# A change to a kernel

A Trainium2 kernel in raw Bass. Each change is traced through the code before it is run; then its result is given, and at the end why.

## The inputs

From the reference program:

~~~python
kernel_name = 'mk_gnn_preln_d2_gnn_r8_a7d9f8'
~~~

The reference program's inputs, by name, type and shape:

~~~text
x: float32 [12500, 32]
src: int32 [400000]
dst: int32 [400000]
edge_attr_16: float32 [400000, 16]
edge_weight: float32 [400000]
L0_gnn_W_bond: float32 [16, 1024]
L0_gnn_b_bond: float32 [1024]
L0_gnn_W_ih: float32 [96, 32]
L0_gnn_W_hh: float32 [96, 32]
L0_gnn_b_ih: float32 [96]
L0_gnn_b_hh: float32 [96]
~~~

## The kernel

This version passes the check below. Parts that the changes do not touch are left out, as marked.

~~~python
from contextlib import ExitStack
import concourse.bass as bass
from concourse import mybir
F32 = mybir.dt.float32
BF16 = mybir.dt.bfloat16
I32 = mybir.dt.int32
ALU = mybir.AluOpType
ACT = mybir.ActivationFunctionType
AX = mybir.AxisListType
P = 128
STEPS = 4
CH = 4
NQ = 4
QP = P // NQ
CPT = QP // CH
# ... lines 16 to 18 left out
J3 = P // CPT
GI = 4
GB = 7
BIG = 1 << 23
EPS = 1e-5
W_ONE, W_DST, W_WEIGHT, W_POS_D, W_LO_D, W3 = 16, 17, 18, 19, 20, 21
K1 = 17
def up(a, b):
    return -(-a // b) * b
class Chain:
    def __init__(self, engine, sem, base=0):
        self.engine, self.sem, self.base, self.n = engine, sem, base, 0
    def __call__(self, instruction):
        instruction.then_inc(self.sem, 1)
        self.n += 1
        self.engine.wait_ge(self.sem, self.base + self.n)
# ... lines 35 to 48 left out
def gnn_program(nc, x, src, dst, attr, weight, w_bond, b_bond, w_ih, w_hh, b_ih, b_hh, out):
    N, D = x.shape
# ... lines 51 to 53 left out
    HB = up(N, P) // P
    HG = up(HB, GB)
    NG = HG // GB
    T1 = E // P
    IT1 = T1 // J1
    T2 = up(T1 + HB, 2 * J2)
    IT2 = T2 // J2
    T3 = up(-(-(E + N * (CH - 1)) // P), 2 * GI * J3)
    IT3 = T3 // J3
    QS = T3 * QP
    QC = QS // CH
    NCH = NQ * QC
    FULL = N // P
    REST = N - FULL * P
    NT = J3 * CPT
    NGR = IT3 // GI
    GW = GI * NT
    assert T3 * P < BIG and T2 * P < BIG and HB <= P and HB * D <= 7 * 512 and NT == P and T2 % 4 == 0
    r3 = nc.dram_tensor("edges_by_node", [T3 * P, W3], F32).ap()
    m2 = nc.dram_tensor("messages_by_bucket", [T2 * P, D + 1], F32).ap()
    st = nc.dram_tensor("chunk_sums", [NCH, D], F32).ap()
    ht = nc.dram_tensor("h_table", [HG * P, D], F32).ap()
    gx = nc.dram_tensor("g_by_chunk", [NCH, D], F32).ap()
    gs = nc.dram_tensor("g_of_every_chunk", [NCH, D], F32).ap()
    flags = nc.dram_tensor("carry_flags", [NCH, 1], F32).ap()
    outer = ExitStack()
    with outer:
        def sem(name):
            return outer.enter_context(nc.semaphore(name))
        def alloc(stack):
            def sb(name, shape, dt=F32):
                return stack.enter_context(nc.sbuf_tensor(name, shape, dt))
            def pb(name, shape, dt=F32):
                return stack.enter_context(nc.psum_tensor(name, shape, dt))
            return sb, pb
        sb, _ = alloc(outer)
        iota_b = sb("iota_b", [P, P], BF16)
        iota1_b = sb("iota1_b", [P, P], BF16)
        iota1_f = sb("iota1_f", [P, P])
        part_f = sb("part_f", [P, 1])
# ... lines 94 to 103 left out
        pack_d = sb("pack_d", [1, T2 // 4], I32)
# ... lines 105 to 113 left out
        def hold(engine):
            engine.sem_inc(s_seen, 1)
        def hi_registers(eng, pack, word):
            w = eng.value_load(pack[0:1, bass.ds(word, 1)], min_val=0, max_val=(1 << 28) - 1)
# ... lines 118 to 120 left out
        with ExitStack() as sort:
# ... lines 122 to 127 left out
            def onehots(eng, out, key, width):
                n = out.shape[1]
                return eng.tensor_tensor(out, iota_b[:, 0:width].unsqueeze(1).broadcast_to([P, n, width]),
                                         key.unsqueeze(2).broadcast_to([P, n, width]), ALU.is_equal)
            def of(keys, it):
                return keys[:, bass.ds(it, 1), :].rearrange("p a u -> p (a u)")
# ... lines 134 to 144 left out
            with ExitStack() as c1:
# ... lines 146 to 164 left out
                def _(sp):
# ... lines 166 to 170 left out
                    for table in (r3, m2, gx):
# ... lines 172 to 187 left out
                def _(dve):
                    ch = Chain(dve, s_cv, steps_v[0])
# ... lines 190 to 192 left out
                    ch(dve.tensor_copy(part_f[:], part_i[:]))
                    ch(dve.tensor_scalar(iota1_f[:], iota_f[:], 1.0, None, ALU.add))
                    ch(dve.tensor_scalar(ident_f[:], iota_f[:], part_f[:, 0:1], None, ALU.is_equal))
                    ch(dve.tensor_copy(ident_b[:], ident_f[:]))
                    ch(dve.tensor_scalar(before_f[:], iota_f[:], part_f[:, 0:1], None, ALU.is_gt))
                    ch(dve.tensor_copy(before_b[:], before_f[:]))
                    ch(dve.tensor_scalar(after_b[:], iota_f[:], part_f[:, 0:1], None, ALU.is_lt))
                    ch(dve.tensor_scalar(rest_b[:], iota_f[:], part_f[:, 0:1], None, ALU.is_le))
# ... lines 201 to 215 left out
                    def build(it, b, i):
                        dve.wait_ge(s_cnt, it + 1)
                        st_ = Chain(dve, s_cv, it * 3 + base)
# ... lines 219 to 230 left out
                def _(act):
                    act.wait_ge(s_split, 2)
                    def build(it, b, i):
# ... lines 234 to 237 left out
                        for u in range(J1):
                            last = act.activation(dist[:, u, :], iota_b[:], ACT.Abs, bias=neg[b][:, u:u + 1], scale=1.0)
                        last.then_inc(s_dist, 1)
# ... lines 241 to 244 left out
                def _(pe):
# ... lines 246 to 249 left out
                    def count(it, b, i):
                        pe.wait_ge(s_oh_v, it + 1)
                        pe.wait_ge(s_oh_a, it + 1)
                        for u in range(J1):
                            pe.matmul(pnode_s[:, 0:HB], oh_s[b][:, u, :], oh_hs[b][:, u, :], start=False, stop=False, skip_group_check=True)
                            last = pe.matmul(pnode_d[:, 0:HB], oh_d[b][:, u, :], oh_hd[b][:, u, :], start=False, stop=False, skip_group_check=True)
                        last.then_inc(s_cnt, 1)
# ... lines 257 to 263 left out
            with ExitStack() as c2:
                sb, pb = alloc(c2)
                tile_i = sb("tile_i", [P, T2], I32)
                tile_f = sb("tile_f", [P, T2])
                at_or_after = sb("at_or_after", [P, T2])
                hi_t = sb("bucket_of_tile", [P, T2])
# ... lines 270 to 272 left out
                first = sb("first_chunk", [P, HB])
# ... lines 274 to 277 left out
                spans_of = [(a, min(512, T2 - a)) for a in range(0, T2, 512)]
# ... lines 279 to 281 left out
                def _(pool):
                    pool.iota(tile_i[:], [[1, T2]], base=0, channel_multiplier=0).then_inc(s_io2, 1)
                @block.vector
                def _(dve):
                    ch = Chain(dve, s_cv, steps_v[0])
                    one = ones_f[:, 0:1].broadcast_to([P, HB])
# ... lines 288 to 293 left out
                    ch(dve.tensor_scalar(ni[:], ps[:, 0:HB], float(P - 1), None, ALU.add))
                    ch(dve.tensor_scalar(ni[:], ni[:], 7, None, ALU.logical_shift_right))
                    ch(dve.tensor_copy(t1[:], ni[:]))
                    ch(dve.tensor_tensor_scan(starts[:], one, t1[:], 0.0, ALU.mult, ALU.add))
# ... lines 298 to 300 left out
                    ch(dve.tensor_scalar(starts[:], starts[:], float(P), None, ALU.mult))
# ... lines 302 to 304 left out
                    for a, m in spans_of:
                        product(ps[:, 0:m], ones_f[0:HB, :], at_or_after[0:HB, a:a + m])
                        ch(dve.tensor_scalar(hi_t[:, a:a + m], ps[:, 0:m], -1.0, None, ALU.add))
# ... lines 308 to 314 left out
                    ch(dve.tensor_scalar(ni[:], nd, float(CH - 1), None, ALU.add))
# ... lines 316 to 319 left out
                    ch(dve.tensor_tensor_scan(first[:], one, colsum[:], 0.0, ALU.mult, ALU.add))
                    ch(dve.tensor_tensor(first[:], first[:], colsum[:], ALU.subtract))
                    product(ps[:, 0:HB], before_f[:], nchunk[:])
                    ch(dve.tensor_tensor(first[:], first[:], ps[:, 0:HB], ALU.add))
                    ch(dve.tensor_scalar(slots[:], first[:], float(CH), None, ALU.mult))
# ... lines 325 to 328 left out
                    ch(dve.tensor_tensor(t1[:], first[:], nchunk[:], ALU.add))
                    ch(dve.tensor_scalar(t1[:], t1[:], -1.0, 0.0, ALU.add, ALU.max))
                    ch(dve.tensor_copy(last_chunk[:, 0:HB], t1[:]))
                    for q in range(NQ - 1):
                        sp_ = spans[:, q, 0:HB]
                        ch(dve.scalar_tensor_tensor(out=sp_, in0=t1[:], scalar=float(QC * (q + 1)), in1=has_edges[:, 0:HB],
                                                    op0=ALU.is_ge, op1=ALU.mult))
                        ch(dve.scalar_tensor_tensor(out=sp_, in0=first[:], scalar=float(QC * (q + 1)), in1=sp_,
                                                    op0=ALU.is_lt, op1=ALU.mult))
                    ch(dve.tensor_scalar(t1[:], has_edges[:, 0:HB], -float(BIG), float(BIG), ALU.mult, ALU.add))
                    ch(dve.tensor_tensor(t1[:], t1[:], first[:], ALU.add))
# ... lines 340 to 371 left out
            with ExitStack() as c3:
# ... lines 373 to 403 left out
                LS = QP.bit_length() - 1
                L3 = J3.bit_length() - 1
# ... lines 406 to 409 left out
                def _(sp):
                    def load(it, b, i):
                        sp.wait_ge(s_row, it + 1)
                        e = bass.ds(it * (P * J1), P * J1)
# ... lines 414 to 418 left out
                def _(pe):
                    pe.matmul(nextf[:, 0:HB], ident_f[:], slots[:], start=True, stop=False, skip_group_check=True)
                    pe.matmul(nextb[:, 0:HB], ident_f[:], starts[:], start=True, stop=False, skip_group_check=True).then_inc(s_init, 1)
                    def body(it, b, i):
                        def turn(u):
# ... lines 424 to 426 left out
                            if u == 0:
                                hold(pe)
# ... lines 429 to 454 left out
                def _(act):
# ... lines 456 to 470 left out
                    def body(it, b, i):
# ... lines 472 to 495 left out
                        act.add(row[b][:, :, W_LO_D], of(lo_d, it), 1.0).then_inc(s_row, 1)
                    pairs(act, IT1, body)
                @block.vector
                def _(dve):
                    KP = 18
                    AHEAD = 3
                    c0 = Chain(dve, s_v3)
                    c0(dve.memset(row[0][:, :, W_ONE], 1.0))
                    c0(dve.memset(row[1][:, :, W_ONE], 1.0))
                    for u in range(J1):
                        c0(dve.tensor_scalar(row_of[:, u, :], part_f[0:2 * J1, 0:1].broadcast_to([2 * J1, P]), float(u), float(P),
                                             ALU.is_equal, ALU.mult))
                        c0(dve.scalar_tensor_tensor(out=row_of[:, u, :], in0=part_f[0:2 * J1, 0:1].broadcast_to([2 * J1, P]),
                                                    scalar=float(u + J1), in1=row_of[:, u, :], op0=ALU.is_equal, op1=ALU.add))
# ... lines 510 to 514 left out
                    def take_keys(it, b):
# ... lines 516 to 520 left out
                        dve.scalar_tensor_tensor(out=key_f[b][:, 2, :], in0=key_f[b][:, 1, :], scalar=float(P), in1=key_f[b][:, 0, :],
                                                 op0=ALU.mult, op1=ALU.add).then_inc(s_kv, 1)
# ... lines 523 to 526 left out
                    def place_r3_a(ch, b):
                        ch(dve.tensor_tensor(slot[:], look[b][:], rep_[b][:], ALU.add))
                        ch(dve.tensor_scalar(quarter[:], slot[:], float(QS), None, ALU.is_ge))
                        for q in (2, 3):
                            ch(dve.scalar_tensor_tensor(out=quarter[:], in0=slot[:], scalar=float(q * QS), in1=quarter[:],
                                                        op0=ALU.is_ge, op1=ALU.add))
                        ch(dve.scalar_tensor_tensor(out=si[:], in0=quarter[:], scalar=-float(QS), in1=slot[:],
                                                    op0=ALU.mult, op1=ALU.add))
                    def place_r3_b(ch, b):
                        ch(dve.tensor_scalar(ti[:], si[:], LS, J3 - 1, ALU.logical_shift_right, ALU.bitwise_and))
                        ch(dve.tensor_copy(slot[:], ti[:]))
                        ch(dve.scalar_tensor_tensor(out=quarter[:], in0=quarter[:], scalar=float(QP * J3), in1=slot[:],
                                                    op0=ALU.mult, op1=ALU.add))
                    def place_r3_c(ch, b):
                        ch(dve.tensor_scalar(ti[:], si[:], QP - 1, L3, ALU.bitwise_and, ALU.logical_shift_left))
# ... lines 542 to 544 left out
                        ch(dve.tensor_tensor(place[b][:], slot[:], quarter[:], ALU.add))
# ... lines 546 to 566 left out
                    def body(it, b, i, first):
                        ch = Chain(dve, s_v3, (it - 1) * KP + base) if not first else None
                        for u in range(J1):
                            t, k = it * J1 + u, ring(b, u)
                            dve.wait_ge(s_bx, t + 1)
                            dve.tensor_tensor_reduce(out=junk[:], in0=nextb[:, 0:HB], in1=o_bd[b][:, u, :], scale=1.0, scalar=0.0,
                                                     op0=ALU.mult, op1=ALU.add, accum_out=bpos[b][:, u:u + 1]).then_inc(s_bxr, 1)
                            dve.wait_ge(s_same, t + 1)
                            dve.scalar_tensor_tensor(out=psame[k][:, 0:P], in0=psame[k][:, 0:P], scalar=key_f[b][:, 2, u:u + 1],
                                                     in1=after_b[:], op0=ALU.is_equal, op1=ALU.mult,
# ... lines 577 to 584 left out
                            dve.tensor_tensor_reduce(out=plook[k][:, 0:HB], in0=plook[k][:, 0:HB], in1=o_hi[b][:, u, :],
                                                     scale=1.0, scalar=0.0, op0=ALU.mult, op1=ALU.add,
                                                     accum_out=look[b][:, u:u + 1]).then_inc(s_lr, 1)
                            if not first and u % 4 == 2 and u // 4 < len(stages):
                                place_stage(u // 4, ch, it - 1, 1 - b, i + b - 1)
                        assert first or ch.n == KP, ch.n
                    pairs_after_first(dve, IT1, body)
                    last = IT1 - 1
                    ch = Chain(dve, s_v3, last * KP + base)
                    for n in range(len(stages)):
                        place_stage(n, ch, last, last % 2, last // 2)
                @block.gpsimd
                def _(pool):
                    for h in range(HB):
                        pool.indirect_dma_start(
                            out=flags, out_offset=bass.IndirectOffsetOnAxis(ap=flag_at[:, h:h + 1], axis=0),
                            in_=zrow[:], in_offset=None, bounds_check=NCH - 1, oob_is_err=False).then_inc(s_flag, 16)
                    def scatter(it, b, i):
                        pool.wait_ge(s_row, it + 3)
                        pool.wait_ge(s_place, it + 3)
                        hold(pool)
                        for u in range(J1):
                            pool.indirect_dma_start(
                                out=r3, out_offset=bass.IndirectOffsetOnAxis(ap=place[b][:, u:u + 1], axis=0),
                                in_=row[b][:, u, :], in_offset=None).then_inc(s_sc[b], 16)
# ... lines 610 to 614 left out
        with lay:
            sb, _ = alloc(lay)
            cat = sb("agg_h_one", [P, HG, 2 * D + 2])
            wb = sb("w_bond_blocks", [P, K1, P])
            wx = sb("w_gru", [2 * D + 2, 4 * D])
            mask4 = sb("chunk_of_row", [P, CPT])
# ... lines 621 to 631 left out
            def norm_relu(dve, ch, xin, xout, tmp):
                ch(dve.tensor_reduce(mean[:], xin, AX.X, ALU.add))
                ch(dve.tensor_scalar(mean[:], mean[:], 1.0 / D, None, ALU.mult))
                ch(dve.tensor_tensor(tmp, xin, mean[:].unsqueeze(2).broadcast_to([P, HG, D]), ALU.subtract))
                ch(dve.tensor_tensor(xout, tmp, tmp, ALU.mult))
                ch(dve.tensor_reduce(var[:], xout, AX.X, ALU.add))
                ch(dve.tensor_scalar(var[:], var[:], 1.0 / D, EPS, ALU.mult, ALU.add))
# ... lines 639 to 642 left out
                ch(dve.tensor_tensor(tmp, tmp, mean[:].unsqueeze(2).broadcast_to([P, HG, D]), ALU.mult))
# ... lines 644 to 646 left out
            with ExitStack() as c6:
                sb, pb = alloc(c6)
                wl = sb("w_bond_rows", [P, K1, D])
                wlt = sb("w_bond_cols", [P, K1, D])
# ... lines 651 to 683 left out
                def _(dve):
                    ch = Chain(dve, s_cv, steps_v[0])
# ... lines 686 to 691 left out
                    ch(dve.tensor_copy(pni[:], part_f[:]))
                    ch(dve.tensor_scalar(pni[:], pni[:], QP - 1, CH.bit_length() - 1, ALU.bitwise_and, ALU.logical_shift_right))
                    ch(dve.tensor_copy(pn[:], pni[:]))
                    ch(dve.tensor_scalar(mask4[:], iota1_f[:, 0:CPT], -1.0, pn[:, 0:1], ALU.add, ALU.is_equal))
# ... lines 696 to 713 left out
            s_t = sem("outer_in_psum")
# ... lines 715 to 731 left out
            s_v6 = sem("step_chain")
            rows3 = r3.rearrange("(i p u) w -> i p (u w)", p=P, u=J3)
            st_rows = st.rearrange("(q i c) d -> i c q d", q=NQ, c=NT)
            flag_rows = flags.rearrange("(q g c) w -> g (w q) c", q=NQ, c=GW)
            GPB = 2
            NB = J3 // GPB
            RING = 4
            KC = K1 * CPT
            with ExitStack() as c7:
                sb, pb = alloc(c7)
                rec = [sb(f"rec3_{j}", [P, J3, W3]) for j in range(GI)]
                hb = [sb(f"h_rows{j}", [P, J3, D]) for j in range(GI)]
                hq = [sb(f"h_by_quarter{b}", [P, J3, NQ, D]) for b in range(2)]
                am = [sb(f"a_masked{b}", [P, J3, K1, CPT]) for b in range(2)]
                ts = [sb(f"outer_sums{b}", [P, K1, GW]) for b in range(2)]
                fl = [sb(f"carry_flags{b}", [P, GW]) for b in range(2)]
                sc = [sb(f"scan{b}", [P, GW]) for b in range(2)]
                sct = [sb(f"scan_t{b}", [P, GI, P]) for b in range(2)]
                cr = sb("carries", [P, NQ - 1, D])
                crt = sb("carry_tmp", [P, GB, D])
                ct = sb("cat_t", [2 * D + 2, GB, P])
                rz = sb("rz", [P, GB, 2 * D])
                tn = sb("tn", [P, GB, D])
                tw = sb("tw", [P, GB, D])
                sums = ts[0][:].rearrange("p k c -> p (k c)")[:, 0:HG * D].rearrange("p (h d) -> p h d", d=D)
                pt = [pb(f"outer{k}", [P, 512]) for k in range(RING)]
                pm = pb("msg_psum", [P, 512])
                px = pb("scan_t_psum", [P, GI, P])
                pg = pb("gates", [P, 8, P])
                block = c7.enter_context(nc.Block())
                def nsteps(eng, body):
                    with eng.Fori(0, STEPS) as s:
                        body(s)
                def groups_of_step(eng, s, body):
                    body(s * IT3, s * NGR, 0, 0, 0, True)
                    body(s * IT3 + GI, s * NGR + 1, 1, 0, 1, False)
                    with eng.Fori(1, NGR // 2) as i:
                        body(s * IT3 + i * (2 * GI), s * NGR + i * 2, 0, i, i * 2, False)
                        body(s * IT3 + i * (2 * GI) + GI, s * NGR + i * 2 + 1, 1, i, i * 2 + 1, False)
                @block.sync
                def _(sp):
                    def step(s):
                        def group(n0, ng, b, i, g, first):
                            for j in range(GI):
                                sp.wait_ge(s_a, n0 + j + 1)
                                sp.wait_ge(s_hb, n0 + j + 1)
                                sp.dma_start(rec[j][:], rows3[bass.ds(g * GI + j, 1)].rearrange("a p w -> (a p) w")).then_inc(s_rec[j], 16)
                            sp.wait_ge(s_scan, ng + 1)
                            sp.dma_start(fl[b][:], flag_rows[bass.ds(g, 1)].rearrange("a q c -> (a q) c")
                                         .unsqueeze(1).broadcast_to([NQ, QP, GW])).then_inc(s_fl[b], 16)
# ... lines 782 to 784 left out
                        for q in range(NQ - 1):
                            sp.dma_start(cr[:, q, :], st[QC * (q + 1) - 1:QC * (q + 1), :].broadcast_to([P, D])).then_inc(s_cr, 16)
                        for g in range(NG):
                            sp.wait_ge(s_new, s * NG + g + 1)
                            sp.dma_start(ht[g * GB * P:(g + 1) * GB * P].rearrange("(h l) d -> l h d", l=P),
                                         cat[:, g * GB:(g + 1) * GB, D:2 * D]).then_inc(s_hw, 16)
                        sp.wait_ge(s_hw, s * (16 * NG) + 16 * NG)
                        hold(sp)
                    nsteps(sp, step)
                @block.gpsimd
                def _(pool):
                    def step(s):
                        pool.wait_ge(s_hw, s * (16 * NG))
                        hold(pool)
                        def group(n0, ng, b, i, g, first):
                            for j in range(GI):
                                pool.wait_ge(s_rec[j], ng * 16 + 16)
                                pool.wait_ge(s_hb, n0 + j + 1)
                                hold(pool)
                                for u in range(J3):
                                    pool.indirect_dma_start(
                                        out=hb[j][:, u, :], out_offset=None, in_=ht,
                                        in_offset=bass.IndirectOffsetOnAxis(ap=rec[j][:, u, W_DST:W_DST + 1].bitcast(I32), axis=0)
                                    ).then_inc(s_hg[j], 16)
                        groups_of_step(pool, s, group)
                        for b in range(2):
                            pool.wait_ge(s_st[b], s * (32 * NGR) + 32 * NGR)
                        hold(pool)
                        for g in range(NG):
                            for h in range(g * GB, (g + 1) * GB):
                                pool.indirect_dma_start(
                                    out=sums[:, h, :], out_offset=None, in_=st,
                                    in_offset=bass.IndirectOffsetOnAxis(ap=last_chunk[:, h:h + 1], axis=0)).then_inc(s_g[g], 16)
                    nsteps(pool, step)
                @block.vector
                def _(dve):
                    K = 2 * (NQ - 1) * NG + 3 * NG
                    dve.memset(hq[0][:], 0.0).then_inc(s_v6, 1)
                    dve.memset(hq[1][:], 0.0).then_inc(s_v6, 1)
                    dve.memset(sc[1][:], 0.0).then_inc(s_v6, 1)
                    dve.wait_ge(s_v6, 3)
                    dve.sem_inc(s_a, GI)
                    dve.sem_inc(s_hb, GI)
                    dve.sem_inc(s_scan, 2)
                    def step(s):
                        def make_a(n, ng, j, b):
                            dve.wait_ge(s_rec[j], ng * 16 + 16)
                            dve.wait_ge(s_t, n * NB + NB)
                            dve.tensor_tensor(am[b][:], rec[j][:, :, 0:K1].unsqueeze(3).broadcast_to([P, J3, K1, CPT]),
                                              mask4[:].unsqueeze(1).unsqueeze(1).broadcast_to([P, J3, K1, CPT]),
                                              ALU.mult).then_inc(s_a, 1)
                        def spread_h(n, ng, j):
                            dve.wait_ge(s_hg[j], ng * (16 * J3) + 16 * J3)
                            dve.wait_ge(s_t, n * NB + NB)
                            for q in range(NQ):
                                k = slice(q * QP, (q + 1) * QP)
                                last = dve.tensor_copy(hq[j % 2][k, :, q, :], hb[j][k, :, :])
                            last.then_inc(s_hb, 1)
                        def scan(ng, b, uses):
                            dve.wait_ge(s_msg, ng + 3)
                            dve.wait_ge(s_fl[b], uses * 16 + 16)
                            dve.wait_ge(s_scan, ng + 2)
                            dve.wait_ge(s_tr, ng + 1)
                            dve.tensor_tensor_scan(sc[b][:], fl[b][:], pm[:, 0:GW],
                                                   sc[1 - b][:, GW - 1:GW], ALU.mult, ALU.add).then_inc(s_scan, 1)
                        def group(n0, ng, b, i, g, first):
                            for j in range(GI):
                                if j + 1 < GI:
                                    make_a(n0 + j + 1, ng, j + 1, (j + 1) % 2)
                                spread_h(n0 + j, ng, j)
                                if j == 1 and not first:
                                    scan(ng - 1, 1 - b, s * (NGR // 2) + i + b - 1)
                            if b == 0:
                                make_a(n0 + GI, ng + 1, 0, 0)
                        make_a(s * IT3, s * NGR, 0, 0)
                        group(s * IT3, s * NGR, 0, 0, 0, True)
                        group(s * IT3 + GI, s * NGR + 1, 1, 0, 1, False)
                        with dve.Fori(1, NGR // 2) as i:
                            make_a(s * IT3 + i * (2 * GI), s * NGR + i * 2, 0, 0)
                            group(s * IT3 + i * (2 * GI), s * NGR + i * 2, 0, i, i * 2, False)
                            group(s * IT3 + i * (2 * GI) + GI, s * NGR + i * 2 + 1, 1, i, i * 2 + 1, False)
                        scan(s * NGR + NGR - 1, 1, s * (NGR // 2) + NGR // 2 - 1)
                        dve.wait_ge(s_tr, s * NGR + NGR + 2)
                        dve.memset(sc[1][:, GW - 1:GW], 0.0).then_inc(s_v6, 1)
                        dve.wait_ge(s_cr, s * (16 * (NQ - 1)) + 16 * (NQ - 1))
                        ch = Chain(dve, s_v6, s * (K + 1) + 4)
                        dve.wait_ge(s_v6, s * (K + 1) + 4)
                        def aggregate(g):
                            c = slice(g * GB, (g + 1) * GB)
                            dve.wait_ge(s_g[g], s * (16 * GB) + 16 * GB)
                            agg = cat[:, c, 0:D]
                            ch(dve.tensor_tensor(agg, sums[:, c, :], has_edges[:, c].unsqueeze(2).broadcast_to([P, GB, D]), ALU.mult))
                            for q in range(NQ - 1):
                                ch(dve.tensor_tensor(crt[:], cr[:, q, :].unsqueeze(1).broadcast_to([P, GB, D]),
                                                     spans[:, q, c].unsqueeze(2).broadcast_to([P, GB, D]), ALU.mult))
                                add = dve.tensor_tensor(agg, agg, crt[:], ALU.add)
                                if q < NQ - 2:
                                    ch(add)
                                else:
                                    add.then_inc(s_agg, 1)
                                    dve.wait_ge(s_agg, s * NG + g + 1)
                        def update(g):
                            c = slice(g * GB, (g + 1) * GB)
                            h = cat[:, c, D:2 * D]
                            dve.wait_ge(s_sig, s * NG + g + 1)
                            ch(dve.tensor_tensor(tn[:], rz[:, :, 0:D], pg[:, 0:GB, 3 * D:4 * D], ALU.mult))
                            dve.tensor_tensor(tn[:], tn[:], pg[:, 0:GB, 2 * D:3 * D], ALU.add).then_inc(s_pre, 1)
                            dve.wait_ge(s_tanh, s * NG + g + 1)
                            ch(dve.tensor_tensor(tw[:], h, tn[:], ALU.subtract))
                            ch(dve.tensor_tensor(tw[:], tw[:], rz[:, :, D:2 * D], ALU.mult))
                            dve.tensor_tensor(h, tw[:], tn[:], ALU.add).then_inc(s_new, 1)
# ... lines 896 to 901 left out
                        assert ch.n == (2 * (NQ - 1)) * NG + 3 * NG == K, (ch.n, K)
                    nsteps(dve, step)
                @block.tensor
                def _(pe):
                    pe.sem_inc(s_t, 2 * NB)
                    pe.sem_inc(s_msg, 2)
                    pe.sem_inc(s_tr, 2)
                    def step(s):
                        def weigh(ng, b, copied):
                            pe.wait_ge(s_ts, copied)
                            pe.wait_ge(s_scan, ng + 2)
                            for k in range(K1):
                                last = pe.matmul(pm[:, 0:GW], wb[:, k, :], ts[b][:, k, :], start=(k == 0), stop=(k == K1 - 1))
                            last.then_inc(s_msg, 1)
                        def turn_scan(ng, b):
                            pe.wait_ge(s_scan, ng + 3)
                            pe.wait_ge(s_sc, ng + 1)
                            hold(pe)
                            for t in range(GI):
                                last = pe.transpose(px[:, t, :], sc[b][:, t * NT:(t + 1) * NT], ident_f[:])
                            last.then_inc(s_tr, 1)
                        def group(n0, ng, b, i, g_, first):
                            for j in range(GI):
                                pe.wait_ge(s_a, n0 + (j + GI + 1))
                                pe.wait_ge(s_hb, n0 + (j + GI + 1))
                                for g in range(NB):
                                    if g == NB // 2 and j == 0 and not first:
                                        weigh(ng - 1, 1 - b, n0 * NB + RING)
                                    if g == NB // 2 and j == 2 and not first:
                                        turn_scan(ng - 1, 1 - b)
                                    pe.wait_ge(s_ts, n0 * NB + (j * NB + g + 1))
                                    for u in range(g * GPB, (g + 1) * GPB):
                                        at = (u - g * GPB) * KC
                                        last = pe.matmul(pt[g % RING][:, at:at + KC], hq[j % 2][:, u, :, :].rearrange("p q d -> p (q d)"),
                                                         am[j % 2][:, u, :, :].rearrange("p k c -> p (k c)"), start=True, stop=True)
                                    last.then_inc(s_t, 1)
                        groups_of_step(pe, s, group)
                        weigh(s * NGR + NGR - 1, 1, s * (IT3 * NB) + IT3 * NB + RING)
                        turn_scan(s * NGR + NGR - 1, 1)
                        for g in range(NG):
                            pe.wait_ge(s_agg, s * NG + g + 1)
                            pe.wait_ge(s_ct, s * NG + g)
                            for h in range(GB):
                                last = pe.transpose(pt[h // 4][0:2 * D + 2, (h % 4) * P:(h % 4 + 1) * P],
                                                    cat[:, g * GB + h, :], ident_f[:])
                            last.then_inc(s_catt, 1)
                            pe.wait_ge(s_ct, s * NG + g + 1)
                            pe.wait_ge(s_pre, s * NG + g)
                            for h in range(GB):
                                last = pe.matmul(pg[:, h, :], ct[:, h, :], wx[:], start=True, stop=True)
                            last.then_inc(s_gate, 1)
                    nsteps(pe, step)
                @block.scalar
                def _(act):
                    act.sem_inc(s_ts, RING)
                    act.sem_inc(s_sc, 1)
                    def step(s):
                        def store(ng, b, uses, g_):
# ... lines 960 to 963 left out
                            for t in range(GI):
                                act.dma_start(st_rows[bass.ds(g_ * GI + t, 1)].rearrange("a c q d -> (a c) q d"),
                                              sct[b][:, t, :].rearrange("c (q d) -> c q d", d=D)).then_inc(s_st[b], 16)
                        def group(n0, ng, b, i, g_, first):
                            act.wait_ge(s_msg, ng + 1)
                            for j in range(GI):
                                for g in range(NB):
                                    if j == 3 and g == 2 and not first:
                                        store(ng - 1, 1 - b, s * (NGR // 2) + i + b - 1, g_ - 1)
                                    act.wait_ge(s_t, n0 * NB + (j * NB + g + 1 + 2 * NB))
                                    w = GPB * CPT
                                    at = j * NT + g * w
                                    act.copy(ts[b][:, :, at:at + w].rearrange("p k (u c) -> p u k c", c=CPT),
                                             pt[g % RING][:, 0:GPB * KC].rearrange("p (u k c) -> p u k c", u=GPB, k=K1)
# ... lines 978 to 980 left out
                        for g in range(NG):
# ... lines 982 to 984 left out
                            act.copy(ct[:, 4:GB, :], pt[1][0:2 * D + 2, 0:(GB - 4) * P].rearrange("p (h l) -> p h l", l=P)).then_inc(s_ct, 1)
                            act.wait_ge(s_gate, s * NG + g + 1)
                            act.wait_ge(s_new, s * NG + g)
                            act.activation(rz[:], pg[:, 0:GB, 0:2 * D], ACT.Sigmoid).then_inc(s_sig, 1)
# ... lines 989 to 1005 left out
            s_mm = sem("message_parts_made")
            s_ms = [sem(f"messages_scattered{r}") for r in range(GI)]
# ... lines 1008 to 1011 left out
            gs_chunks = gs.rearrange("(i k u) d -> i k (u d)", k=NQ * CPT, u=J3)
            sb, _ = alloc(lay)
            xs = sb("x_then_x2", [P, HG, D])
            with ExitStack() as c8:
                sb, pb = alloc(c8)
                sums = sb("g_rows", [P, HG, D])
                tmp = sb("ln_tmp2", [P, HG, D])
                deg = sb("deg", [P, HG])
                rec = [sb(f"rec7_{r}", [P, J3, W3]) for r in range(GI)]
                ge = [sb(f"g_of_rows{r}", [P, J3, D]) for r in range(GI)]
                ms = [sb(f"ms{r}", [P, J3, D + 1]) for r in range(GI)]
                ix = [sb(f"ix{r}", [P, J3], I32) for r in range(GI)]
                fx = [sb(f"fx{r}", [P, J3]) for r in range(GI)]
                gl = [sb(f"gl{b}", [P, GI, P]) for b in range(2)]
                fl = [sb(f"carry_flags7_{b}", [P, GW]) for b in range(2)]
                gsp = [sb(f"gsp{b}", [P, GW]) for b in range(2)]
                gpm = sb("gsp_by_chunk_of_tile", [P, GI, NT])
                gc = [sb(f"gc{b}", [P, GI, P]) for b in range(2)]
                sv = sb("span_rows", [P, NQ, D])
                pgt = pb("pgt", [P, 512])
                pgb = pb("pgb", [P, GI, P])
                block = c8.enter_context(nc.Block())
                MP = 5
                def message_groups(eng, spread, rows):
                    spread(0, 0, 0)
                    with eng.Fori(0, NGR // 2 - 1) as i:
                        spread(i * 2 + 1, 1, i)
                        rows(i * 2, 0, i)
                        spread(i * 2 + 2, 0, i + 1)
                        rows(i * 2 + 1, 1, i)
                    spread(NGR - 1, 1, NGR // 2 - 1)
                    rows(NGR - 2, 0, NGR // 2 - 1)
                    rows(NGR - 1, 1, NGR // 2 - 1)
                @block.sync
                def _(sp):
                    sp.wait_ge(s_xz2, 1)
                    sp.dma_start(xs[:, 0:FULL, :], node_rows(x, FULL * P)).then_inc(s_x2, 16)
                    if REST:
                        sp.dma_start(xs[0:REST, FULL, :], x[FULL * P:N, :]).then_inc(s_x2, 16)
                    sp.wait_ge(s_gs, 16 * HB)
                    def spread(g, b, i):
                        sp.wait_ge(s_gt, g + 1)
                        for j in range(GI):
                            sp.dma_start(gl[b][:, j, :].rearrange("c (q d) -> c q d", d=D),
                                         gx_rows[bass.ds(g * GI + j, 1)].rearrange("a c q d -> (a c) q d")).then_inc(s_gl[b], 16)
                        sp.wait_ge(s_gsc, g + 1)
                        sp.dma_start(fl[b][:], flag_rows[bass.ds(g, 1)].rearrange("a q c -> (a q) c")
                                     .unsqueeze(1).broadcast_to([NQ, QP, GW])).then_inc(s_fl2[b], 16)
                    def rows(g, b, i):
                        for j in range(GI):
                            sp.wait_ge(s_mm, (g * GI + j) * MP + MP)
                            sp.dma_start(rec[j][:], rows3[bass.ds(g * GI + j, 1)].rearrange("a p w -> (a p) w")).then_inc(s_rl[j], 16)
                            if j == 0:
                                sp.wait_ge(s_gst[b], i * (16 * GI) + 16 * GI)
                            sp.dma_start(ge[j][:].rearrange("p u d -> p (u d)"),
                                         gs_chunks[bass.ds(g * GI + j, 1)].rearrange("a k w -> (a k) w")
                                         .unsqueeze(1).broadcast_to([NQ * CPT, CH, J3 * D])).then_inc(s_ge[j], 16)
                    message_groups(sp, spread, rows)
                @block.vector
                def _(dve):
                    ch = Chain(dve, s_cv, steps_v[0])
# ... lines 1073 to 1076 left out
                    ch(dve.tensor_tensor(xs[:], xs[:], cat[:, :, D:2 * D], ALU.add))
                    norm_relu(dve, ch, xs[:], gt[:], tmp[:])
                    ch(dve.memset(dis[:], 0.0))
                    ch(dve.memset(deg[:], 1.0))
                    ch(dve.tensor_scalar(deg[:, 0:HB], node_d[:, 0:HB], 1.0, None, ALU.max))
                    ch(dve.tensor_copy(var[:], deg[:]))
                    dve.sem_inc(s_sq, 1)
                    s_ln[0] += 1
                    dve.wait_ge(s_sqd, s_ln[0])
                    ch(dve.reciprocal(deg[:], var[:]))
                    ch(dve.tensor_scalar(dis[:, 0:HB], node_d[:, 0:HB], 0.5, None, ALU.is_gt))
                    ch(dve.tensor_tensor(dis[:], dis[:], deg[:], ALU.mult))
                    ch(dve.tensor_tensor(gt[:], gt[:], dis[:].unsqueeze(2).broadcast_to([P, HG, D]), ALU.mult))
                    dve.sem_inc(s_g7, 1)
                    ch(dve.memset(sv[:], 0.0))
                    for q in range(NQ - 1):
                        ch(dve.tensor_tensor(tmp[:], gt[:], spans[:, q, :].unsqueeze(2).broadcast_to([P, HG, D]), ALU.mult))
                        ch(dve.tensor_reduce(sv[:, q + 1, :], tmp[:].rearrange("p h d -> p d h"), AX.X, ALU.add))
                    dve.sem_inc(s_sv, 1)
                    dve.wait_ge(s_ini, 1)
                    ch(dve.tensor_copy(gsp[1][:, GW - 1:GW], pgb[:, 0, 0:1]))
                    steps_v[0] += ch.n
                    dve.sem_inc(s_mm, MP * GI)
                    dve.sem_inc(s_gsc, 2)
                    def spread(g, b, i):
                        dve.wait_ge(s_gt, g + 3)
                        dve.wait_ge(s_fl2[b], i * 16 + 16)
                        dve.wait_ge(s_gsc, g + 2)
                        dve.wait_ge(s_gtb, g + 2)
                        dve.tensor_tensor_scan(gsp[b][:], fl[b][:], pgt[:, 0:GW],
                                               gsp[1 - b][:, GW - 1:GW], ALU.mult, ALU.add).then_inc(s_gsc, 1)
                        dve.wait_ge(s_gsc, g + 3)
                        dve.tensor_copy(gpm[:].rearrange("p j (c u) -> p j u c", c=CPT),
                                        gsp[b][:].rearrange("p (j u c) -> p j u c", j=GI, c=CPT)).then_inc(s_gpm, 1)
                    def rows(g, b, i):
                        for j in range(GI):
                            n = g * GI + j
                            dve.wait_ge(s_rl[j], g * 16 + 16)
                            dve.wait_ge(s_ms[j], g * (16 * J3))
                            dve.tensor_scalar(fx[j][:], rec[j][:, :, W_ONE], -float(BIG), float(BIG), ALU.mult, ALU.add).then_inc(s_mm, 1)
                            dve.tensor_copy(ix[j][:], rec[j][:, :, W_POS_D].bitcast(I32)).then_inc(s_mm, 1)
                            dve.tensor_copy(ms[j][:, :, D], rec[j][:, :, W_LO_D]).then_inc(s_mm, 1)
                            dve.wait_ge(s_ge[j], g * 16 + 16)
                            dve.tensor_tensor(ms[j][:, :, 0:D], ge[j][:],
                                              rec[j][:, :, W_WEIGHT:W_WEIGHT + 1].broadcast_to([P, J3, D]), ALU.mult).then_inc(s_mm, 1)
                            dve.wait_ge(s_mm, n * MP + (MP * GI + MP - 1))
                            dve.tensor_tensor(ix[j][:], ix[j][:], fx[j][:], ALU.add).then_inc(s_mm, 1)
                    message_groups(dve, spread, rows)
                @block.scalar
                def _(act):
                    for n in (2, 3):
                        act.wait_ge(s_sq, n)
                        act.sqrt(var[:], var[:]).then_inc(s_sqd, 1)
                    act.sem_inc(s_gc, 1)
                    def spread(g, b, i):
                        act.wait_ge(s_gtb, g + 3)
                        act.wait_ge(s_gst[b], i * (16 * GI))
                        act.copy(gc[b][:], pgb[:]).then_inc(s_gc, 1)
                        act.wait_ge(s_gc, g + 2)
                        for t in range(GI):
                            act.dma_start(gs_rows[bass.ds(g * GI + t, 1)].rearrange("a k q d -> (a k) q d"),
# ... lines 1138 to 1142 left out
                def _(pe):
# ... lines 1144 to 1147 left out
                    def spread(g, b, i):
                        pe.wait_ge(s_gl[b], i * (16 * GI) + 16 * GI)
                        pe.wait_ge(s_gsc, g + 2)
                        hold(pe)
                        for j in range(GI):
                            last = pe.transpose(pgt[:, j * NT:(j + 1) * NT], gl[b][:, j, :], ident_f[:])
                        last.then_inc(s_gt, 1)
                        pe.wait_ge(s_gpm, g + 1)
                        pe.wait_ge(s_gc, g + 1)
                        hold(pe)
                        for j in range(GI):
                            last = pe.transpose(pgb[:, j, :], gpm[:, j, :], ident_f[:])
                        last.then_inc(s_gtb, 1)
                    message_groups(pe, spread, lambda g, b, i: None)
                @block.gpsimd
                def _(pool):
                    pool.wait_ge(s_g7, 1)
                    for h in range(HB):
                        pool.indirect_dma_start(
                            out=gx, out_offset=bass.IndirectOffsetOnAxis(ap=flag_at[:, h:h + 1], axis=0),
                            in_=sums[:, h, :], in_offset=None, bounds_check=NCH - 1, oob_is_err=False).then_inc(s_gs, 16)
                    def rows(g, b, i):
                        for j in range(GI):
                            pool.wait_ge(s_mm, (g * GI + j) * MP + (MP * GI + MP))
                            hold(pool)
                            for u in range(J3):
                                pool.indirect_dma_start(
                                    out=m2, out_offset=bass.IndirectOffsetOnAxis(ap=ix[j][:, u:u + 1], axis=0),
                                    in_=ms[j][:, u, :], in_offset=None,
                                    bounds_check=T2 * P - 1, oob_is_err=False).then_inc(s_ms[j], 16)
                    message_groups(pool, lambda g, b, i: None, rows)
                    for j in range(GI):
                        pool.wait_ge(s_ms[j], 16 * J3 * NGR)
            s_ldn = [sem(f"messages_loaded{b}") for b in range(2)]
            s_on = sem("onehots_n")
            s_sum = sem("messages_summed")
            s_acc0 = sem("sums_cleared")
            s_z8 = sem("zeros_8")
            s_y = sem("y_made")
            s_out = sem("out_stored")
            rows8 = m2.rearrange("(i p u) w -> i p (u w)", p=P, u=J2)
            with ExitStack() as c9:
                sb, pb = alloc(c9)
                mr = [sb(f"mr{b}", [P, J2, D + 1]) for b in range(2)]
                on = [sb(f"on{b}", [P, J2, P]) for b in range(2)]
                zero = sb("zero8", [P, 512])
                y = sb("y", [P, HB, D])
                acc = pb("node_sums", [P, 7 * 512])
                block = c9.enter_context(nc.Block())
                G = J2 // 4
                @block.sync
                def _(sp):
                    def load(it, b, i):
                        sp.wait_ge(s_sum, it + 1)
                        sp.dma_start(mr[b][:], rows8[bass.ds(it, 1)].rearrange("a p w -> (a p) w")).then_inc(s_ldn[b], 16)
# ... lines 1203 to 1213 left out
                def _(dve):
                    dve.memset(zero[:], 0.0).then_inc(s_z8, 1)
                    def build(it, b, i):
                        dve.wait_ge(s_ldn[b], i * 16 + 16)
                        dve.wait_ge(s_sum, it + 1)
                        for u in range(J2):
                            last = dve.tensor_scalar(on[b][:, u, :], iota1_f[:], mr[b][:, u, D:D + 1], None, ALU.is_equal)
                        last.then_inc(s_on, 1)
                    pairs(dve, IT2, build)
                    dve.wait_ge(s_sum, IT2 + 2)
                    ch = Chain(dve, s_cv, steps_v[0])
                    ch(dve.tensor_tensor(y[:], acc[:, 0:HB * D].rearrange("p (h d) -> p h d", d=D),
                                         dis[:, 0:HB].unsqueeze(2).broadcast_to([P, HB, D]), ALU.mult))
                    dve.tensor_tensor(y[:], y[:], xs[:, 0:HB, :], ALU.add).then_inc(s_y, 1)
                @block.tensor
                def _(pe):
# ... lines 1230 to 1233 left out
                    def body(it, b, i):
                        regs = [hi_registers(pe, pack_d, it * G + g) for g in range(G)]
                        pe.wait_ge(s_on, it + 1)
                        for u in range(J2):
                            last = pe.matmul(acc[:, bass.ds(regs[u // 4][u % 4] * D, D)], on[b][:, u, :], mr[b][:, u, 0:D],
                                             start=False, stop=False, skip_group_check=True)
                        last.then_inc(s_sum, 1)
# ... lines 1241 to 1243 left out
def kernel(**inputs):
# ... lines 1245 to 1250 left out
    for name in _INS:
        a = _np.ascontiguousarray(inputs[name])
        arrays[f"in_{name}_dram"] = a
        args.append(nc.dram_tensor(f"in_{name}_dram", a.shape, _mybir.dt.from_np(a.dtype), kind="ExternalInput").ap())
    shape = inputs["x"].shape
    args.append(nc.dram_tensor("out_0_dram", shape, _mybir.dt.float32, kind="ExternalOutput").ap())
# ... lines 1257 to 1259 left out
~~~

## The check

Each version is built for the chip and then run in the instruction-level simulator with its race detector on. The run must end, and the outputs must be finite and agree with the reference within bounds. A version can fail by a data race, a semaphore race, a deadlock, NaN or inf, wrong values, a read of memory that it has not written, or a refusal by the build. The simulator fills memory that was never written with NaN and refuses most reads of bytes that still belong to an earlier tile. The race detector takes semaphore waits and drains, with what follows from them, as order. Queue order serves between TensorE's matmuls and transposes, except in the row-tile case below; on another engine it does not order a compute instruction's write after an earlier compute instruction's read, whatever the distance. It also counts as data races, when nothing orders them, two engines on one PSUM bank and 32-partition quadrant, reads included; two matmuls from different row tiles of one tiling mode into one bank and quadrant; and two Pool instructions in which different Q7 cores both read or both write the same 16 partitions, the cores being counted from each operand's start partition. A wait on an engine's compute instruction covers its earlier compute instructions. Most reads of SBUF or PSUM bytes last written under another tensor's name are refused, padding included.

## Change 1, to the kernel above

~~~diff
--- before.py
+++ after.py
@@ -70,7 +70,8 @@
     GW = GI * NT
     assert T3 * P < BIG and T2 * P < BIG and HB <= P and HB * D <= 7 * 512 and NT == P and T2 % 4 == 0
     r3 = nc.dram_tensor("edges_by_node", [T3 * P, W3], F32).ap()
-    m2 = nc.dram_tensor("messages_by_bucket", [T2 * P, D + 1], F32).ap()
+    m2_all = nc.dram_tensor("messages_by_bucket", [T2 * P + P, D + 1], F32).ap()
+    m2 = m2_all[0:T2 * P]
     st = nc.dram_tensor("chunk_sums", [NCH, D], F32).ap()
     ht = nc.dram_tensor("h_table", [HG * P, D], F32).ap()
     gx = nc.dram_tensor("g_by_chunk", [NCH, D], F32).ap()
@@ -1028,6 +1029,7 @@
                 gpm = sb("gsp_by_chunk_of_tile", [P, GI, NT])
                 gc = [sb(f"gc{b}", [P, GI, P]) for b in range(2)]
                 sv = sb("span_rows", [P, NQ, D])
+                spare = sb("spare_row", [P, 2])
                 pgt = pb("pgt", [P, 512])
                 pgb = pb("pgb", [P, GI, P])
                 block = c8.enter_context(nc.Block())
@@ -1095,6 +1097,8 @@
                     dve.sem_inc(s_sv, 1)
                     dve.wait_ge(s_ini, 1)
                     ch(dve.tensor_copy(gsp[1][:, GW - 1:GW], pgb[:, 0, 0:1]))
+                    ch(dve.tensor_scalar(spare[:, 0:1], part_f[:], float(T2 * P), None, ALU.add))
+                    ch(dve.tensor_scalar(spare[:, 1:2], spare[:, 0:1], -1.0, None, ALU.mult))
                     steps_v[0] += ch.n
                     dve.sem_inc(s_mm, MP * GI)
                     dve.sem_inc(s_gsc, 2)
@@ -1113,7 +1117,7 @@
                             n = g * GI + j
                             dve.wait_ge(s_rl[j], g * 16 + 16)
                             dve.wait_ge(s_ms[j], g * (16 * J3))
-                            dve.tensor_scalar(fx[j][:], rec[j][:, :, W_ONE], -float(BIG), float(BIG), ALU.mult, ALU.add).then_inc(s_mm, 1)
+                            dve.tensor_scalar(fx[j][:], rec[j][:, :, W_ONE], spare[:, 1:2], spare[:, 0:1], ALU.mult, ALU.add).then_inc(s_mm, 1)
                             dve.tensor_copy(ix[j][:], rec[j][:, :, W_POS_D].bitcast(I32)).then_inc(s_mm, 1)
                             dve.tensor_copy(ms[j][:, :, D], rec[j][:, :, W_LO_D]).then_inc(s_mm, 1)
                             dve.wait_ge(s_ge[j], g * 16 + 16)
@@ -1172,9 +1176,8 @@
                             hold(pool)
                             for u in range(J3):
                                 pool.indirect_dma_start(
-                                    out=m2, out_offset=bass.IndirectOffsetOnAxis(ap=ix[j][:, u:u + 1], axis=0),
-                                    in_=ms[j][:, u, :], in_offset=None,
-                                    bounds_check=T2 * P - 1, oob_is_err=False).then_inc(s_ms[j], 16)
+                                    out=m2_all, out_offset=bass.IndirectOffsetOnAxis(ap=ix[j][:, u:u + 1], axis=0),
+                                    in_=ms[j][:, u, :], in_offset=None).then_inc(s_ms[j], 16)
                     message_groups(pool, lambda g, b, i: None, rows)
                     for j in range(GI):
                         pool.wait_ge(s_ms[j], 16 * J3 * NGR)
~~~

### Trace

1. The diff, hunk by hunk.
 - DRAM: `messages_by_bucket` grows to `T2 * P + P` rows under the name `m2_all`; `m2` becomes the view `m2_all[0:T2 * P]`.
 - SBUF: `spare` is a new [P, 2] fp32 tensor in `c8`.
 - Vector prologue: two `ch(...)` steps are added, on `s_cv`, writing `spare[:, 0:1]` and `spare[:, 1:2]`.
 - Vector `rows`: the immediates ∓BIG of the `fx[j]` step become `spare[:, 1:2]` and `spare[:, 0:1]`.
 - Pool `rows`: the scatter goes to `m2_all` with no `bounds_check`. It reads `ix[j]` and `ms[j]` and increments `s_ms[j]` as before.

2. DRAM view. `m2` still has T2*P rows from offset 0, so `rows8 = m2.rearrange("(i p u) w -> i p (u w)", p=P, u=J2)` divides as before: T2 is a multiple of 2*J2. The loop `for table in (r3, m2, gx)` writes the view; its body is left out. The new rows T2*P to T2*P+127 are not in the view, so `rows8` never reads them. Any absence of zeroing there is therefore harmless, and no read of unwritten bytes follows.

3. Space and name of `spare`. It takes 8 bytes per partition before padding, a small growth. Its writers are the two `ch` steps. Its readers are the second of those steps and the `fx` step, both under the same name. Column 0 is written before column 1 reads it, with a `Chain` wait between.

4. Are `spare` and the `fx` step ordered on the Vector engine? `Chain.__call__` does `then_inc(self.sem, 1)` and then `wait_ge(self.sem, self.base + self.n)`, so both writes have completed before `dve.sem_inc(s_mm, MP * GI)`. The stale-scalar danger, a [P,1] value read too soon by the next op, is closed by that wait.

5. Semaphore counts. The steps stand before `steps_v[0] += ch.n`, so the count added rises by 2. In `c9`, `Chain(dve, s_cv, steps_v[0])` starts from the larger base. `s_mm` still gets MP = 5 increments per row tile: `fx`, `ix` copy, `ms[:, :, D]`, the product and the add. At n = 0 the final wait is 20 + 4 = 24, which is 20 from `sem_inc` plus four. The scatter waits for 25, and at n = 1 for 30. No threshold moves.

6. Operand legality. `tensor_scalar` gets two pointer scalars. The Trainium skill's Vector page says two [P, 1] scalars must share a dtype; both are fp32. All operands start at partition 0, so no quadrant question arises. `part_f` is in the outer stack, fp32 [P, 1], and is already used as an operand.

7. Values. Let X = T2*P + p. A real edge has W_ONE = 1, giving 1*(-X) + X = 0 exactly, since X is below 2^24 by `T2 * P < BIG`. So `ix` is the true position. An empty row has W_ONE = 0, giving X; its W_POS_D is zero if the `r3` clearing loop writes zeros, which its role indicates though the body is left out. Hence `ix` = T2*P + p, at most T2*P + 127, the last row of `m2_all`. The removed bounds check leaves no access outside. An `out` without `bounds_check` is the form the `r3` scatter already uses.

8. Duplicates inside one DMA? The DMA for column u takes `ix[j][:, u:u + 1]`, one index per partition. Empty rows land at T2*P + p with p distinct, and real positions lie below T2*P. The indices of one transfer are unique, so that question closes here.

9. Duplicates between DMAs? p does not depend on u, j or g. Take g = 0, j = 0: u = 0 and u = 1 each write row T2*P + 3 whenever partition 3 is empty in both columns. How often is it? `CPT = QP // CH` = 8 and J3 = 16. A chunk is 4 slots on consecutive partitions in one column (`mask4` shifts p by 2 bits), and a node of degree d fills ceil(d/4) chunks. The fourth slot stays empty for every last chunk whose degree is not a multiple of 4. T3 is sized for `E + N * (CH - 1)` slots, rounded up, so tail chunks are wholly empty as well. In a fully empty tail tile all 16 columns write all 128 spare rows. Repeats are effectively certain.

10. Is anything ordering them? Between `indirect_dma_start` for u = 0 and for u = 1 there is only the loop `for u in range(J3)`; no wait. Both increment `s_ms[j]` by 16 and the next issues at once. The Trainium skill's DMA page says transfers through the same engine or queue are not ordered in their writes, and nothing orders them across the 16 engines; the completion semaphore is the ordering there is. Across j, tile j = 1 goes to `s_ms[1]`, and Pool waits only on `s_mm`. The wait `dve.wait_ge(s_ms[j], g * (16 * J3))` is for an earlier group and covers no transfer of the same group. So up to 64 transfers of a group may write one row together.

11. Did the old code have this? Empty rows had index BIG, beyond `bounds_check=T2 * P - 1` with `oob_is_err=False`, so they were dropped; the surviving positions are unique per edge. The overlap is new. The data is harmless, as nobody reads those rows, but two unordered writes to the same DRAM bytes are a race regardless.

12. Remaining places. `ms[j]` for an empty row holds W_WEIGHT times `ge`, finite if that weight is zero or any finite value. The closing waits `pool.wait_ge(s_ms[j], 16 * J3 * NGR)` still count every transfer, so no hang arises.

13. Weighing. Values, indices, semaphores and operands close. The write-write overlap on the spare rows stays open and appears in the first groups. If the detector resolves indirect rows, it reports it. If it does not follow indirect destinations row by row, the version would pass, because the results do not depend on those rows. The forecast is a data race on DRAM.

Verdict before the run: it fails with a data race (chance of passing: 29 in 100).

### Result

The version failed with a data race.

~~~text
RaceCondition: Single-core race (core 0)
WRITE(messages_by_bucket) without proper synchronization with prior op WRITE(messages_by_bucket) that updates messages_scattered0 to 16, but this WRITE only waited on messages_scattered0 >= 0. Both are SDMA packets (numbered per (queue, engine) ring, over the whole run, in the order their producers registered them): prior is packet #17537 on SWDGE queue 0 (qPoolDynamic) engine 5; current is packet #17539 on SWDGE queue 0 (qPoolDynamic) engine 5: same ring (engine 5), but no packet from #17537 up to (not including) #17539 carries DMB or WB, and a bit on the later packet itself orders nothing be [cut]
Prior Instruction I-9687 :  PL DMACopy out=[dt.float32@messages_by_bucket_set:[[33, 413824], [1, 33]]] in=[dt.float32@ms0_set:[[528, 128], [1, 33]], dt.int32@ix0_set:[[16, 128], [1, 1]], R[Pool_last_index_9685]] queue=qPoolDynamic mode=Copy oob_is_err=True cce_op=AluOpType.bypass single_packet=False ant_dge_precooked=False  update:S[messages_scattered0]+=16
Current Instruction I-9693 :  PL DMACopy out=[dt.float32@messages_by_bucket_set:[[33, 413824], [1, 33]]] in=[dt.float32@ms0_set+66:[[528, 128], [1, 33]], dt.int32@ix0_set+2:[[16, 128], [1, 1]], R[Pool_last_index_9691]] queue=qPoolDynamic mode=Copy oob_is_err=True cce_op=AluOpType.bypass single_packet=False ant_dge_precooked=False  update:S[messages_scattered0]+=16
~~~

## Trying a fix

Steps 9 and 10 hold: I-9687 and I-9693 are the u = 0 and u = 1 scatters from ms0 (offset 66 = 2 * 33, one column further in), and packets #17537 and #17539 meet on messages_by_bucket, waiting only for messages_scattered0 >= 0. Each (j, u, p) needs its own spare row.

~~~diff
--- before.py
+++ after.py
@@ -71,5 +71,5 @@
     assert T3 * P < BIG and T2 * P < BIG and HB <= P and HB * D <= 7 * 512 and NT == P and T2 % 4 == 0
     r3 = nc.dram_tensor("edges_by_node", [T3 * P, W3], F32).ap()
-    m2_all = nc.dram_tensor("messages_by_bucket", [T2 * P + P, D + 1], F32).ap()
+    m2_all = nc.dram_tensor("messages_by_bucket", [(T2 + GI * J3) * P, D + 1], F32).ap()
     m2 = m2_all[0:T2 * P]
     st = nc.dram_tensor("chunk_sums", [NCH, D], F32).ap()
@@ -1030,5 +1030,5 @@
                 gc = [sb(f"gc{b}", [P, GI, P]) for b in range(2)]
                 sv = sb("span_rows", [P, NQ, D])
-                spare = sb("spare_row", [P, 2])
+                spare = sb("spare_row", [P, GI * J3])
                 pgt = pb("pgt", [P, 512])
                 pgb = pb("pgb", [P, GI, P])
@@ -1098,6 +1098,6 @@
                     dve.wait_ge(s_ini, 1)
                     ch(dve.tensor_copy(gsp[1][:, GW - 1:GW], pgb[:, 0, 0:1]))
-                    ch(dve.tensor_scalar(spare[:, 0:1], part_f[:], float(T2 * P), None, ALU.add))
-                    ch(dve.tensor_scalar(spare[:, 1:2], spare[:, 0:1], -1.0, None, ALU.mult))
+                    ch(dve.tensor_scalar(spare[:], iota1_f[:, 0:GI * J3], float(P), part_f[:, 0:1], ALU.mult, ALU.add))
+                    ch(dve.tensor_scalar(spare[:], spare[:], float((T2 - 1) * P), None, ALU.add))
                     steps_v[0] += ch.n
                     dve.sem_inc(s_mm, MP * GI)
@@ -1118,5 +1118,6 @@
                             dve.wait_ge(s_rl[j], g * 16 + 16)
                             dve.wait_ge(s_ms[j], g * (16 * J3))
-                            dve.tensor_scalar(fx[j][:], rec[j][:, :, W_ONE], spare[:, 1:2], spare[:, 0:1], ALU.mult, ALU.add).then_inc(s_mm, 1)
+                            dve.scalar_tensor_tensor(out=fx[j][:], in0=rec[j][:, :, W_ONE], scalar=0.0,
+                                                     in1=spare[:, j * J3:(j + 1) * J3], op0=ALU.is_equal, op1=ALU.mult).then_inc(s_mm, 1)
                             dve.tensor_copy(ix[j][:], rec[j][:, :, W_POS_D].bitcast(I32)).then_inc(s_mm, 1)
                             dve.tensor_copy(ms[j][:, :, D], rec[j][:, :, W_LO_D]).then_inc(s_mm, 1)
~~~

An empty slot now goes to T2*P + (j*J3 + u)*P + p, distinct across the 64 transfers of a group. Reuse in the next group follows the full wait on s_ms[j], through s_mm. Counts stay: two chain steps and five s_mm increments per tile. Indices end at the tensor's last row and stay exact in fp32. The risks are 256 bytes of SBUF per partition and empty rows likely holding W_ONE and W_POS_D of zero; both look small. Chance of passing: 88 in 100.

The patched version passed the check.

The run confirms that distinct spare rows cure the fault for the check, with no added waits; the patched version was not run on a chip. The cause misreads the pair: "u = 0 and u = 1" and "one column further in" are false, since 66 = 2 * 33 and `ix0_set+2` give u = 2. Given up are the two pointer scalars and the small table: 8192 spare rows replace 128. Zero fields in empty rows were a guess at left-out lines.

## Why change 1 failed

The deciding rule is from the Trainium skill's DMA page: two writes through the same engine and queue are not ordered without a wait on the first one's completion. Before the change, `bounds_check=T2 * P - 1, oob_is_err=False` dropped every empty row, and the surviving edge positions are distinct.

A chip's result would not change (not run): `rows8` views only the T2\*P rows, so the spare rows are never read.

On a chip. Only the checker objects to this; by the code and the pages no harm to the result on a chip follows (not run).

The trace in hindsight. The forecast of the trace was right, and steps 9 and 10 decided it.

One statement in step 9 is not supported: "In a fully empty tail tile all 16 columns write all 128 spare rows". By `place_r3_a` and `float(QP * J3)`, a tile holds 32 partitions from each of four quarters of the slots. The unused end therefore empties the last quarter's 32 partitions first. All 128 would need quarter 0 unfilled too, which no printed size shows. The collision needs only two empty slots on one partition whose transfers have no wait between them.

The other counts hold on recount: CPT 8, J3 16, waits 24, 25 and 30, 64 transfers. Steps 7, 9 and 11 lean on the left-out clearing of `r3`. The two results settle step 13's doubt: the detector does follow indirect rows, since the patched version still scatters without waits between columns and passes once the rows are distinct.

To carry over. When dropped out-of-bounds scatter rows are redirected to real spare rows, check that the spare index is unique across all transfers in flight, not only within one DMA.
